# A change to a kernel

A Trainium2 kernel in Tile. Each change is traced through the code before it is run; then its result is given, and at the end why.

## The inputs

From the reference program:

~~~python
kernel_name = 'mk_perceiver_d2_seqx_r2_80a6e5'
~~~

The reference program's inputs, by name, type and shape:

~~~text
x: float32 [8, 64, 512]
ctx_1024: float32 [8, 1601, 512]
L0_xattn_Wq: float32 [512, 512]
L0_xattn_bq: float32 [512]
L0_xattn_Wk: float32 [512, 512]
L0_xattn_bk: float32 [512]
L0_xattn_Wv: float32 [512, 512]
L0_xattn_bv: float32 [512]
L0_xattn_Wo: float32 [512, 512]
L0_xattn_bo: float32 [512]
L0_attn_W_qkva: float32 [1536, 512]
L0_attn_gamma: float32 [512]
L0_ffn_router_w: float32 [512, 8]
L0_ffn_router_b: float32 [8]
L0_ffn_expert_w: float32 [8, 512, 512]
L0_ffn_expert_b: float32 [8, 512]
L1_xattn_Wk: float32 [512, 512]
L1_xattn_Wv: float32 [512, 512]
L1_xattn_bv: float32 [512]
L1_xattn_Wq: float32 [512, 512]
L1_xattn_bq: float32 [512]
L1_xattn_Wo: float32 [512, 512]
L1_xattn_bo: float32 [512]
L1_attn_Wq: float32 [512, 512]
L1_attn_bq: float32 [512]
L1_attn_Wl: float32 [512, 128]
L1_attn_bl: float32 [128]
L1_attn_Wk: float32 [128, 512]
L1_attn_bk: float32 [512]
L1_attn_Wv: float32 [128, 512]
L1_attn_bv: float32 [512]
L1_attn_Wo: float32 [512, 512]
L1_attn_bo: float32 [512]
L1_ffn_in_proj_w: float32 [1536, 512]
L1_ffn_in_proj_b: float32 [1536]
L1_ffn_out_proj_w: float32 [512, 512]
L1_ffn_out_proj_b: float32 [512]
L1_ffn_ln1_g: float32 [512]
L1_ffn_ln1_b: float32 [512]
L1_ffn_ln2_g: float32 [512]
L1_ffn_ln2_b: float32 [512]
L1_ffn_wg: float32 [512, 8]
L1_ffn_w1: float32 [8, 512, 2048]
L1_ffn_b1: float32 [8, 2048]
L1_ffn_w2: float32 [8, 2048, 512]
L1_ffn_b2: float32 [8, 512]
~~~

## The kernel

This version passes the check below. Parts that the changes do not touch are left out, as marked.

~~~python
from contextlib import ExitStack
import concourse.bass as bass
import concourse.tile as tile
from concourse import mybir
from concourse.bass import ts
from concourse.masks import make_identity
from concourse._compat import with_exitstack
F32 = mybir.dt.float32
AF = mybir.ActivationFunctionType
ALU = mybir.AluOpType
AX = mybir.AxisListType
PSUM = bass.MemoryType.PSUM
B, S, D = 8, 64, 512
NT = 4
# ... lines 15 to 20 stand in the diff
COLS = {}
_n = 0
for _name, _w in [
    ("L0_xattn_bq", 4), ("L0_xattn_bk", 4), ("L0_xattn_bv", 4), ("L0_attn_gamma", 4),
    ("L1_xattn_bq", 4), ("L1_xattn_bv", 4), ("L1_attn_bq", 4), ("L1_attn_bl", 1),
    ("L1_attn_bk", 4), ("L1_attn_bv", 4), ("L1_ffn_in_proj_b", 12), ("L1_ffn_b1", 128),
]:
    COLS[_name] = (_n, _n + _w)
    _n += _w
NCOLS = _n
ROWS = ["L0_xattn_bo", "L1_xattn_bo", "L1_attn_bo", "L1_attn_bv", "L1_ffn_out_proj_b",
        "L1_ffn_ln1_g", "L1_ffn_ln1_b", "L1_ffn_ln2_g", "L1_ffn_ln2_b"]
CMASK, CTRI, CONE, CIOTA, NCST = 0, 128, 256, 384, 896
@with_exitstack
def perceiver_kernel(ctx: ExitStack, tc: tile.TileContext, a: dict, out: bass.AP):
    nc = tc.nc
    const = ctx.enter_context(tc.tile_pool(name="const", bufs=1))
    small = ctx.enter_context(tc.tile_pool(name="small", bufs=4))
    pools = {}
    count = [0]
    def name(s):
        count[0] += 1
        return f"{s}_{count[0]}"
    def ps(tag, shape=(128, 512), bufs=None):
        n = name(tag)
        return pools["psum"].tile(list(shape), F32, tag=tag, name=n, bufs=bufs)
    def sm(shape, tag, bufs=None):
        return small.tile(list(shape), F32, tag=tag, name=name(tag), bufs=bufs)
    x = const.tile([128, NT, D], F32, tag="x", name="x")
    cols = const.tile([128, NCOLS], F32, tag="cols", name="cols")
    nc.sync.dma_start(cols, a["cols"])
    ident = const.tile([128, 128], F32, tag="ident", name="ident")
    make_identity(nc, ident)
    def col(nm, i=0):
        c = COLS[nm][0] + i
        return cols[:, c : c + 1]
    def load_w(pool, tag, src, bufs=None):
# ... lines 58 to 61 left out
    def load_row(pool, nm):
        r = pool.tile([128, D], F32, tag="row_" + nm, name=name("row_" + nm))
        nc.sync.dma_start(r, a["rows"][ROWS.index(nm)].partition_broadcast(128))
# ... lines 65 to 67 left out
    def rsqrt(dst, var):
        nc.gpsimd.tensor_scalar_add(dst, var, 1e-5)
        nc.gpsimd.tensor_tensor(dst, dst, half[:, 0:1], ALU.pow)
    def layer_norm(dst, src, g=None, b=None):
        st = sm([128, 6], "ln_st")
        nc.vector.bn_stats(st, src)
        mv = sm([128, 2], "ln_mv")
        nc.vector.bn_aggr(mv, st)
        rs = sm([128, 1], "ln_rs")
        rsqrt(rs, mv[:, 1:2])
        nc.vector.tensor_scalar(dst, src, mv[:, 0:1], rs, ALU.subtract, ALU.mult)
        if g is not None:
            nc.vector.tensor_mul(dst, dst, g)
            nc.vector.tensor_add(dst, dst, b)
    def transpose_rows(dst, src, scale=None, permute=False):
        for c in range(DC):
            p = ps("pt")
            for t in range(NT):
                nc.tensor.transpose(p[:, ts(t, 128)], src[:, t, ts(c, 128)], ident)
# ... lines 87 to 91 left out
            elif scale is not None:
                nc.vector.tensor_scalar_mul(dst[:, c, :], p, col(scale, c))
            elif c % 2:
                nc.scalar.copy(dst[:, c, :], p)
            else:
                nc.vector.tensor_copy(dst[:, c, :], p)
    def mm_T(p, w, off, xT):
        nk = xT.shape[1]
        for c in range(nk):
            nc.tensor.matmul(p, w[c][:, off : off + 128], xT[:, c, :], start=(c == 0), stop=(c == nk - 1))
    def linear_T(dst, w, xT, bias=None, boff=0, off0=0):
        for e in range(DC):
            p = ps("pp")
            mm_T(p, w, off0 + e * 128, xT)
            if bias is None:
# ... lines 107 to 109 left out
    def mm_rows(p, xT, t, w):
        nk = xT.shape[1]
        for c in range(nk):
            nc.tensor.matmul(p, xT[:, c, ts(t, 128)], w[c], start=(c == 0), stop=(c == nk - 1))
    def evac_max(s, c, n, p, mx, i):
        nc.vector.tensor_scalar(
            s[:, c : c + n], p[:, :n], 1.0, None, ALU.mult, ALU.max, accum_out=mx[:, i : i + 1]
        )
    def softmax_exp(s, mx, scale):
        m = sm([128, 1], "sx_m")
        nc.vector.reduce_max(m, mx, axis=AX.X)
        nm = sm([128, 1], "sx_nm")
        nc.vector.tensor_scalar_mul(nm, m, -scale)
        rs = sm([128, 1], "sx_rs")
        nc.scalar.activation(s, s, AF.Exp, bias=nm, scale=scale, accum_out=rs)
        rr = sm([128, 1], "sx_rr")
        nc.vector.reciprocal(rr, rs)
        return rr
    def transpose_probs(dst, s):
        for g in range(4):
            blocks = SB[4 * g : 4 * g + 4]
            p = ps("pt")
            for i, (s0, n) in enumerate(blocks):
                nc.tensor.transpose(p[:n, ts(i, 128)], s[:, s0 : s0 + n], ident)
# ... lines 134 to 136 left out
            if g % 2:
                nc.scalar.copy(o, p[:n, : k * 128])
            else:
                nc.vector.tensor_copy(o, p[:n, : k * 128])
    def small_softmax(v, groups, n, scale):
        m = sm([128, groups], "ss_m")
        nc.vector.reduce_max(m, v, axis=AX.X)
        nc.vector.tensor_sub(v, v, m.unsqueeze(2).to_broadcast([128, groups, n]))
        nc.scalar.activation(v, v, AF.Exp, scale=scale)
        r = sm([128, groups], "ss_r")
# ... lines 147 to 165 stand in the diff
    def transpose_small(dst, src):
        p = ps("pt")
        nc.tensor.transpose(p[:, :128], src.rearrange("p t e -> p (t e)"), ident)
        for t in range(NT):
            nc.vector.tensor_copy(dst[:, ts(t, 128)], p[32 * t : 32 * t + E, :128])
    def chunks(p):
        return p.rearrange("p (c t) -> p c t", c=DC)
    def scan_tile(t, w, tile_, bank):
        st = sm([128, 6], "ln_st")
        nc.vector.bn_stats(st, x[:, t, :])
        mv = sm([128, 2], "ln_mv")
        nc.vector.bn_aggr(mv, st)
        rs = sm([128, 1], "ln_rs")
        rsqrt(rs, mv[:, 1:2])
        nrm = sm([128, 1], "nrm", 2)
        nc.gpsimd.tensor_scalar(nrm, mv[:, 1:2], rs, rs, ALU.mult, ALU.mult)
        nc.gpsimd.tensor_scalar(nrm, nrm, float(D), 1e-24, ALU.mult, ALU.max)
        nc.gpsimd.tensor_tensor(nrm, nrm, half[:, 0:1], ALU.pow)
        nc.gpsimd.tensor_scalar(nrm, nrm, rs, float(D) ** 0.5, ALU.mult, ALU.mult)
        xn = tile_("xn")
        nc.vector.tensor_scalar(xn, x[:, t, :], mv[:, 0:1], nrm, ALU.subtract, ALU.mult)
        p = bank()
        for c in range(DC):
            nc.tensor.transpose(p[:, ts(c, 128)], xn[:, ts(c, 128)], ident)
        xnT = tile_("xnT")
        g0 = COLS["L0_attn_gamma"][0]
        nc.vector.tensor_mul(
            chunks(xnT), chunks(p), cols[:, g0 : g0 + DC].unsqueeze(2).to_broadcast([128, DC, 128])
        )
        def proj(i):
            p = bank()
            for e in range(DC):
                for c in range(DC):
                    nc.tensor.matmul(
                        p[:, ts(e, 128)], w[i][c][:, ts(e, 128)], xnT[:, ts(c, 128)], start=(c == 0), stop=(c == 3)
                    )
            return p
        g = tile_("g")
        nc.scalar.activation(g, proj(2), AF.Exp, scale=-1.0)
        nc.vector.tensor_scalar_add(g, g, 1.0)
        nc.vector.reciprocal(g, g)
        nc.gpsimd.memset(g.rearrange("p (s l) -> p s l", l=S)[:, :, 0:1], 0.0)
        y = tile_("y")
        nc.vector.tensor_tensor_scan(y, g, proj(1), 0.0, ALU.mult, ALU.add)
        nc.vector.tensor_mul(y, y, proj(0))
        p = bank()
# ... lines 212 to 217 stand in the diff
        kvp = st.enter_context(tc.tile_pool(name="kvp", bufs=4))
        scale = 32.0 ** -0.5
        pc = {}
        kT, kTt = {}, {}
        vU, vT = {}, {}
        tails = {}
        wk = xp.tile([128, DC, D], F32, tag="k", name="k")
        wv = xp.tile([128, DC, D], F32, tag="v", name="v")
        T = {nm: xp.tile([128, 4, 2, 256], F32, tag="T" + nm, name="T" + nm) for nm in "kv"}
        qT = xp.tile([128, DC, D], F32, tag="qT", name="qT")
# ... lines 228 to 230 left out
        def col2(nm, i):
            c = COLS[nm][0] + i
            return cols[:, c : c + 2]
        def piece():
            return kvp.tile([128, 2, 256], F32, tag="pc", name=name("pc"), bufs=11)
        def load_unit(b, u, between=None):
            A = {}
            for i, j in ((0, 0), (0, 1), (1, 0), (1, 1)):
                t = piece()
# ... lines 240 to 244 left out
                if between:
                    between.pop(0)()
            S = [piece() for _ in range(4)]
# ... lines 248 to 257 left out
        def load_kv(nm, w, j):
            nc.sync.dma_start(
                w[:, 2 * j : 2 * j + 2, :], a["L0_xattn_W" + nm][256 * j : 256 * j + 256].rearrange("(c p) e -> p c e", p=128)
            )
        def combine(nm, w):
            B_ = {(i, j): w[:, 2 * i : 2 * i + 2, ts(j, 256)] for i in range(2) for j in range(2)}
            t = T[nm]
# ... lines 265 to 268 left out
            W[nm] = (B_[0, 0], B_[1, 0], B_[1, 1], t[:, 3], t[:, 0], t[:, 1], t[:, 2])
        def winograd(mm, first, mid, put):
            s1 = first(mm(0))
            put(0, 0, mm(1), s1)
            u2 = mid(mm(5), s1, False)
            v5 = mid(mm(4), u2, True)
            put(0, 1, mm(2), v5)
            p7 = mm(6)
            put(1, 1, p7, v5)
            u3 = mid(p7, u2, False)
            put(1, 0, mm(3), u3)
        def temp():
            return kvp.tile([128, 512], F32, tag="tm", name=name("tm"), bufs=3)
        def project_k(b, u):
# ... lines 283 to 285 left out
            def mm(i):
                p = ps("pp", bufs=3)
                for e in range(2):
                    for d in range(2):
                        nc.tensor.matmul(
                            p[:, ts(e, 256)], Wk[i][:, d, ts(e, 128)], A[i][:, d, :], start=(d == 0), stop=(d == 1)
                        )
                return p
            def first(p):
# ... lines 295 to 300 left out
            def mid(p, s, more):
                t = temp()
                if more:
                    for e in range(2):
                        nc.vector.scalar_tensor_tensor(
                            t[:, ts(e, 256)], p[:, ts(e, 256)], dbk[:, e : e + 1], s[:, ts(e, 256)], ALU.add, ALU.add
# ... lines 307 to 316 left out
        def project_v(b, u):
# ... lines 318 to 321 left out
            def mm(i):
                p = ps("pp", bufs=3)
                for k in range(2):
                    for d in range(2):
                        nc.tensor.matmul(
                            p[:, ts(k, 256)], A[i][:, d, ts(k, 128)], Wv[i][:, d, :], start=(d == 0), stop=(d == 1)
                        )
                return p
            def first(p):
# ... lines 331 to 346 left out
                p = ps("pp", bufs=3)
# ... lines 348 to 358 left out
            p = ps("pp", bufs=3)
# ... lines 360 to 368 left out
        def scores(b, ec):
# ... lines 370 to 372 left out
                p = ps("psc", (128, 2, 512))
# ... lines 374 to 383 left out
            nm = sm([128, 2], "sx_nm")
            nc.vector.tensor_scalar_mul(nm, m, -scale)
            rs = sm([128, 2], "sx_rs")
# ... lines 387 to 393 left out
        def attend(b, ec, s, rs, pa, rq):
            for g in range(7):
# ... lines 396 to 398 left out
                p = ps("pt", (128, 2, 2, 128), 2)
# ... lines 400 to 408 left out
                for j in range(len(kts)):
                    k = 2 * g + j
                    for i in range(2):
                        nc.tensor.matmul(
                            pa[64 * i : 64 * i + 64, ec, :], values(b, k, 128 * ec + 64 * i),
                            pT[:n, j, i, :], start=(k == 0), stop=(k == 12),
                        )
            rr = sm([128, 2], "sx_rr")
            nc.vector.reciprocal(rr, rs)
# ... lines 418 to 423 left out
        def keep(b, pa, oU):
            for h in range(4):
                o = oU[32 * h : 32 * h + 32, :, ts(b % 2, 64)]
                v = pa[32 * h : 32 * h + 32, :, ts(h % 2, 64)]
                if h % 2:
                    nc.scalar.copy(o, v)
                else:
                    nc.vector.tensor_copy(o, v)
        def project_o(t, oU, rq):
            wo = []
            for e in range(DC):
                w = piece().rearrange("p a b -> p (a b)") if t < NT - 1 else last_wo[e]
                if t < NT - 1:
                    nc.sync.dma_start(w, a["L0_xattn_Wo"][ts(e, 128), :])
                wo.append(w)
            p = ps("pt", bufs=2)
            for e in range(DC):
                nc.tensor.transpose(p[:, ts(e, 128)], oU[:, e, :], ident)
            o = xq.tile([128, D], F32, tag="oX", name=name("o"), bufs=2)
            nc.vector.tensor_mul(
                o.rearrange("p (h d) -> p h d", h=16), p.rearrange("p (h d) -> p h d", h=16),
                rq.unsqueeze(2).to_broadcast([128, 16, 32]),
            )
            p = ps("pt", bufs=2)
            for e in range(DC):
                nc.tensor.transpose(p[:, ts(e, 128)], o[:, ts(e, 128)], ident)
            oT = xq.tile([128, DC, 128], F32, tag="oX", name=name("oT"), bufs=2)
            for e in range(DC):
                nc.vector.tensor_scalar_add(oT[:, e, :], p[:, ts(e, 128)], col("L0_xattn_bv", e))
            p = ps("pt", bufs=2)
# ... lines 454 to 456 left out
        with tc.tile_pool(name="qp", bufs=1) as qp:
            load_kv("k", wk, 0)
            load_unit(0, 0, [lambda: load_kv("k", wk, 1)] + 3 * [lambda: None])
# ... lines 460 to 462 left out
            wq = load_w(qp, "wq", a["L0_xattn_Wq"])
            load_unit(0, 1)
            bo = load_row(qp, "L0_xattn_bo")
# ... lines 466 to 468 left out
            xn = qp.tile([128, NT, D], F32, tag="xn", name="xn")
            xnT = qp.tile([128, DC, D], F32, tag="xnT", name="xnT")
            combine("k", wk)
# ... lines 472 to 475 left out
            for t in range(NT):
                layer_norm(xn[:, t, :], x[:, t, :])
                nc.gpsimd.tensor_add(x[:, t, :], x[:, t, :], bo)
            for c in range(DC):
                p = ps("pt", bufs=2)
                for t in range(NT):
                    nc.tensor.transpose(p[:, ts(t, 128)], xn[:, t, ts(c, 128)], ident)
                if c % 2:
                    nc.scalar.copy(xnT[:, c, :], p)
                else:
                    nc.vector.tensor_copy(xnT[:, c, :], p)
            for e in range(DC):
                p = ps("pt", bufs=2)
                mm_T(p, [wq[:, c, :] for c in range(DC)], e * 128, xnT)
                nc.scalar.activation(qT[:, e, :], p, AF.Identity, bias=col("L0_xattn_bq", e))
        xq = st.enter_context(tc.tile_pool(name="xq", bufs=1))
        queries(0)
        project_k(0, 1)
        tail_k(0)
        project_v(0, 1)
        load_unit(0, 2)
        project_k(0, 2)
        nxt = scores(0, 0)
        tail_v(0)
        project_v(0, 2)
        oU = rq = None
        last_wo, w_scan = [], [[], [], []]
        for b in range(B):
            if b == B - 1:
                for i in (2, 1, 0, 3):
                    for c in range(0, DC, 2):
                        if i in (1, 2):
                            w = [piece().rearrange("p a b -> p (a b)") for _ in range(2)]
                        else:
                            w = kvp.tile([128, 2, D], F32, tag="vU", name=name("wl"), bufs=10)
                            w = [w[:, 0, :], w[:, 1, :]]
                        for k in range(2):
# ... lines 513 to 518 stand in the diff
            more = b + 1 < B
            if more:
                queries(b + 1)
                load_unit(b + 1, 0)
            pa = ps("pa", (128, DC, 128))
            for ec in range(DC):
                cur = nxt
                if ec < 3:
# ... lines 527 to 539 left out
                        if b % 2:
                            load_tail((b + 1) // 2)
                            tail_k((b + 1) // 2)
                        tail_v(b + 1)
                        nxt = scores(b + 1, 0)
                attend(b, ec, *cur, pa, rq)
                if more and ec == 3:
                    project_v(b + 1, 2)
# ... lines 548 to 555 stand in the diff
    rings = [wp]
    def ring_tile():
        r = rings.pop(0)
        rings.append(r)
        return r.tile([128, 2, D], F32, tag="w", name=name("w"))
    def weights(src):
        w = []
        for j in range(2):
            t = ring_tile()
            nc.sync.dma_start(t, src[256 * j : 256 * j + 256, :].rearrange("(c p) e -> p c e", p=128))
            w += [t[:, 0, :], t[:, 1, :]]
# ... lines 567 to 630 stand in the diff
        nc.tensor.matmul(p, w, m, start=start, stop=stop)
        n = m.free_size()
        clock[0] += share * max(2 * 0.85 * n, 230.0)
    def flip(p, v):
        nc.tensor.transpose(p, v, ident)
        clock[0] += 137.0
    class Event:
        at = None
        def set(self, later=0.0):
            self.at = clock[0] + later
    def interleave(threads):
        live = [[0.0, depth, th] for depth, th in threads]
        def ready(r):
            if isinstance(r[0], Event):
                return 1e12 if r[0].at is None else r[0].at
# ... lines 646 to 656 left out
    def row(nm, pool=None, bufs=3):
        r = (pool or md).tile([128, D], F32, tag="row", name=name("row"), bufs=bufs)
        nc.sync.dma_start(r, a["rows"][ROWS.index(nm)].partition_broadcast(128))
        return r
    def t1(nm):
        return ml.tile([128, D], F32, tag="t1", name=name(nm), bufs=6)
    def t2(nm):
        return md.tile([128, D], F32, tag="t2", name=name(nm), bufs=14)
    def resident(nm, src):
        w = ml.tile([128, src.shape[0] // 128, src.shape[1]], F32, tag=nm, name=nm, bufs=1)
        nc.sync.dma_start(w, src.rearrange("(c p) e -> p c e", p=128))
        return w
    def proj_tile(p, w, xT):
        nk = len(w)
        for e in range(DC):
            for c in range(nk):
                mm(p[:, ts(e, 128)], w[c][:, ts(e, 128)], xT[:, ts(c, 128)], c == 0, c == nk - 1)
    def rows_tile(p, w, xT):
        for c in range(DC):
            mm(p, xT[:, ts(c, 128)], w[c], c == 0, c == 3)
    def add_cols(dst, p, nm, k=0):
        c0 = COLS[nm][0] + k
        nc.vector.tensor_add(
            chunks(dst), chunks(p), cols[:, c0 : c0 + DC].unsqueeze(2).to_broadcast([128, DC, 128])
        )
    def split(w):
        return [w[:, c, :] for c in range(w.shape[1])]
    def flip_tile(v):
        p = ps("pt")
        for c in range(DC):
            flip(p[:, ts(c, 128)], v[:, ts(c, 128)])
        return p
    COPY, NORM, SOFT, SMALL = 1000.0, 4300.0, 3500.0, 5400.0
    x_in = [Event() for _ in range(NT)]
    q_in = [Event() for _ in range(2)]
    s_in = [Event() for _ in range(NT)]
    x_mid = [Event() for _ in range(NT)]
# ... lines 694 to 717 stand in the diff
            xT1.append(big("xT1"))
            qT1.append(big("qT1"))
            qkT.append(big("qkT"))
        for t in (2 * h, 2 * h + 1):
            yield x_in[t]
            nc.scalar.copy(xT1[0][:, :, ts(t, 128)], chunks(flip_tile(xns[t])))
        yield COPY
        r = ts(h, 256)
        for src, w, dst in ((xT1[0], wq, qT1[0]), (qT1[0], wk, qkT[0])):
            for e2 in range(2):
                p = ps("pp")
                for e in (2 * e2, 2 * e2 + 1):
                    o = p[:, ts(e % 2, 256)]
                    for c in range(DC):
                        mm(o, w[c][:, ts(e, 128)], src[:, c, r], c == 0, c == 3)
                for e in (2 * e2, 2 * e2 + 1):
                    o = p[:, ts(e % 2, 256)]
                    if dst is qT1[0]:
# ... lines 736 to 738 left out
                yield 0.0
            yield COPY
        q_in[h].set()
    scale = 512.0 ** -0.5
    def scores1(bp):
        yield q_in[bp // 2]
        s = ml.tile([128, SK], F32, tag="s", name=name("s"))
        mx = sm([128, 4], "mx")
        for c, (c0, n) in enumerate(CH):
            if clock[0] < held[0]:
                yield held[0] - clock[0]
            p = ps("psc")
            if c < 3:
                kts = []
                for h in range(2):
                    k = []
                    for j in range(2):
# ... lines 756 to 759 left out
                        k += split(kt)
                    kts.append(k)
            else:
                kt = ml.tile([128, 2, DC, n], F32, tag="ct", name=name("ct"))
# ... lines 764 to 768 left out
            for d in range(DC):
                for h in range(2):
                    mm(
# ... lines 772 to 775 left out
            if c < 2:
                yield 0.0
        if bp == NT - 1:
            scored.set()
        probs1[bp] = s, softmax_exp(s, mx, scale)
        s_in[bp].set(SOFT)
# ... lines 782 to 785 left out
    def latent_weights():
        for n in ("Wv", "Wo"):
            w = big("w" + n)
            nc.sync.dma_start(w, a["L1_xattn_" + n].rearrange("(c p) e -> p c e", p=128))
            wvo.append(w)
        lw["q"] = resident("lwq", a["L1_attn_Wq"])
        lw["l"] = resident("wl", a["L1_attn_Wl"])
        lw["kv"] = ml.tile([128, 2, D], F32, tag="wkv", name="wkv", bufs=1)
# ... lines 794 to 796 left out
        lw["bo"], lw["bv"] = row("L1_attn_bo", ml), row("L1_attn_bv", ml)
    lw = {}
    def attend1(bp):
        yield s_in[bp]
# ... lines 801 to 803 left out
        acc = ps("pa")
# ... lines 805 to 821 left out
        def turn(c):
            blocks = SB[4 * c : 4 * c + 4]
            r = blocks[0][1]
            p = ps("pt")
            for i, (s0, _) in enumerate(blocks):
                flip(p[:r, ts(i, 128)], s[:, s0 : s0 + r])
            pT = t1("pT")
            w = len(blocks) * 128
            if c % 2:
                nc.scalar.copy(pT[:r, :w], p[:r, :w])
            else:
                nc.vector.tensor_copy(pT[:r, :w], p[:r, :w])
            return pT
# ... lines 835 to 855 left out
        p = ps("pp")
# ... lines 857 to 860 left out
        p = ps("pp")
# ... lines 862 to 867 left out
        nc.gpsimd.tensor_add(x[:, bp, :], x[:, bp, :], lw["bo"])
        x_mid[bp].set(COPY + NORM)
    def latent(t):
        yield x_mid[t]
        xn = xns[t]
        xnT = t2("xnT")
        nc.scalar.copy(xnT, flip_tile(xn))
        yield COPY
        p = ps("pp")
# ... lines 877 to 880 left out
        p = ps("pp")
# ... lines 882 to 884 left out
        p = ps("pp")
# ... lines 886 to 888 left out
        p = ps("pp")
# ... lines 890 to 893 left out
        banks = [ps("psc") for _ in range(2)]
# ... lines 895 to 903 left out
        for i in range(2):
# ... lines 905 to 911 left out
            rs = md.tile([128, 8], F32, tag="la_r", name=name("la_r"))
# ... lines 913 to 926 left out
        banks = [ps("pp") for _ in range(2)]
# ... lines 928 to 946 left out
        p = ps("pp")
# ... lines 948 to 951 left out
        if t == NT - 1:
            latents.close()
            rings.append(ctx.enter_context(tc.tile_pool(name="wp2", bufs=14, reuse_waits="tile")))
    mh = {}
    SPAN = [(0, 64), (64, 96), (96, 128)]
    def mha_turn():
        for t in range(NT):
# ... lines 959 to 971 left out
            if t:
                yield COPY
                x_t[t - 1].set()
    x_t = [Event() for _ in range(3)]
# ... lines 976 to 979 left out
    def mha():
        yield x_t[0]
        yield scored
        w = [weights(a["L1_ffn_in_proj_w"][:, ts(i, D)]) for i in range(3)]
        wo = weights(a["L1_ffn_out_proj_w"])
        dst = [big("qT")]
        for k, (c0, c1) in enumerate(SPAN):
            if k:
                yield x_t[k]
            for i in range(2):
                if k == 0 and i == 1:
                    yield crossed
                    dst.append(big("kT"))
                m = c1 - c0
                es = 1 if m < 64 else 2
                for e0 in range(0, DC, 4 // es):
                    p = ps("pp")
                    for e in range(e0, e0 + 4 // es):
                        o = p[:, ts(e - e0, 4 * m)].rearrange("p (g m) -> p g m", g=4)
                        for c in range(DC):
                            mm(o, w[i][c][:, ts(e, 128)], part(mh["x"][:, c, :], c0, c1), c == 0, c == 3)
                    b0 = COLS["L1_ffn_in_proj_b"][0] + 4 * i + e0
                    n = 4 // es
                    nc.vector.tensor_add(
                        dst[i][:, e0 : e0 + n, :].rearrange("p e (g m) -> p e g m", g=4)[:, :, :, c0:c1],
                        p.rearrange("p (e g m) -> p e g m", e=n, g=4),
                        cols[:, b0 : b0 + n].unsqueeze(2).unsqueeze(3).to_broadcast([128, n, 4, m]),
                    )
                    yield 0.0
        vr = []
        def value(g):
            p = ps("pp")
            for c in range(DC):
                mm(p, mh["x"][:, c, ts(g, 128)], w[2][c], c == 0, c == 3)
            v = t2("vr")
            nc.scalar.copy(v, p)
            vr.append(v)
        oT = big("oT")
        pbs = []
        def score(g):
            p = ps("psc")
            for h in range(4):
                mm(p[:, ts(h, 128)], dst[0][:, h, ts(g, 128)], dst[1][:, h, ts(g, 128)])
            pb = t2("pb")
            v = pb.rearrange("p (h k) -> p h k", h=4)
            nc.vector.tensor_add(v, p.rearrange("p (h k) -> p h k", h=4), mh["mask"].unsqueeze(1).to_broadcast([128, 4, 128]))
            m = md.tile([128, 8], F32, tag="la_m", name=name("la_m"))
            nc.vector.reduce_max(m[:, :4], v, axis=AX.X)
            nc.vector.tensor_sub(v, v, m[:, :4].unsqueeze(2).to_broadcast([128, 4, 128]))
            nc.scalar.activation(pb, pb, AF.Exp, scale=128.0 ** -0.5)
            rs = md.tile([128, 8], F32, tag="la_r", name=name("la_r"))
            nc.vector.reduce_sum(rs[:, :4], v, axis=AX.X)
            nc.vector.reciprocal(rs[:, :4], rs[:, :4])
            nc.gpsimd.tensor_mul(v, v, rs[:, :4].unsqueeze(2).to_broadcast([128, 4, 128]))
            pbs.append(pb)
        def turn(g):
            pT = t2("pT")
            nc.scalar.copy(pT, flip_tile(pbs[g]))
            return pT
        def weigh(g, pT):
            p = ps("pa")
            for h in range(4):
                mm(p[:, ts(h, 128)], vr[g][:, ts(h, 128)], pT[:, ts(h, 128)])
# ... lines 1043 to 1052 left out
        pT0 = turn(0)
        score(3)
        value(2)
        pT1 = turn(1)
        weigh(0, pT0)
        value(3)
        pT2 = turn(2)
        weigh(1, pT1)
        pT3 = turn(3)
# ... lines 1062 to 1068 stand in the diff
    mh["mask"] = md.tile([128, 128], F32, tag="mask", name="mask", bufs=1)
    nc.vector.tensor_copy(
        mh["mask"].rearrange("p (b c) -> p b c", c=16), m16.unsqueeze(1).to_broadcast([128, 8, 16])
    )
    mh["ob"], mh["g1"], mh["b1"] = [row("L1_ffn_" + n) for n in ("out_proj_b", "ln1_g", "ln1_b")]
    held_order = ctx.enter_context(tc.manual_schedule(engines={mybir.EngineType.PE}))
    interleave(
        [(t, latent(t)) for t in range(NT)]
        + [(t - 1.1, attend1(t)) for t in range(NT)]
# ... lines 1078 to 1084 stand in the diff
    def affine_norm(dst, src, g, b):
        st = sm([128, 6], "ln_st")
        nc.vector.bn_stats(st, src)
        mv = sm([128, 2], "ln_mv")
        nc.vector.bn_aggr(mv, st)
        rs = sm([128, 1], "ln_rs")
# ... lines 1091 to 1097 stand in the diff
    def out_rows(t):
        p = ps("pp")
        for c in range(DC):
            mm(p, mh["o"][:, c, ts(t, 128)], mh["wo"][c], c == 0, c == 3)
        nc.vector.tensor_add(y1[:, t, :], y1[:, t, :], p)
        affine_norm(y1[:, t, :], y1[:, t, :], mh["g1"], mh["b1"])
    def turn_rows(t):
        nc.scalar.copy(yT[:, :, ts(t, 128)], chunks(flip_tile(y1[:, t, :])))
    def logits(t):
        for c in range(DC):
            mm(plg[:, t, :], yT[:, c, ts(t, 128)], rw[:, c, :], c == 0, c == 3)
    for step in (
        (out_rows, 0), (out_rows, 1), (out_rows, 2), (turn_rows, 0), (out_rows, 3), (logits, 0), (turn_rows, 1),
        (logits, 1), (turn_rows, 2), (logits, 2), (turn_rows, 3), (logits, 3),
    ):
        step[0](step[1])
    tri, ones = cst[:, CTRI : CTRI + 128], cst[:, CONE : CONE + 128]
    lg = sm([128, NT, E], "lg", 1)
    nc.vector.tensor_copy(lg, plg)
    oh, gate, idx = route(lg, iota)
    p = ps("pa", (128, NT, E))
    for t in range(NT):
        mm(p[:, t:, :], tri if t == 0 else ones, oh[:, : NT - t, :] if t else oh, t == 0, t == NT - 1)
    plc = sm([128, NT, E], "plc", 1)
    nc.vector.tensor_mul(plc, oh, p)
    loc = sm([128, NT], "loc", 1)
    nc.vector.reduce_sum(loc, plc, axis=AX.X)
    over = sm([128, NT], "over", 1)
    nc.vector.tensor_scalar(over, loc, float(CAP), 1e4, ALU.is_ge, ALU.mult)
    slot = sm([128, NT], "slot", 1)
    nc.vector.tensor_scalar(slot, idx, float(E), float(CAP), ALU.add, ALU.mult)
    nc.vector.tensor_add(slot, slot, loc)
    nc.vector.tensor_add(slot, slot, over)
    xdT, dT = big("xdT"), big("dT")
    g2, b2 = [row("L1_ffn_" + n) for n in ("ln2_g", "ln2_b")]
    halves = [slice(0, 64), slice(64, 128)]
    disps, eb, hTs, yes = {}, {}, {}, {}
    def dispatch2(q):
        d = t2("disp")
        disps[q] = d
        for t in range(NT):
            nc.vector.tensor_scalar(d[:, ts(t, 128)], iota[:, ts(q, 128)], slot[:, t : t + 1], None, ALU.is_equal)
        p = ps("pp")
        for c in range(DC):
            for t in range(NT):
                mm(p[:, ts(c, 128)], y1[:, t, ts(c, 128)], d[:, ts(t, 128)], t == 0, t == 3)
        nc.vector.tensor_copy(xdT[:, :, ts(q, 128)], chunks(p))
        e = t2("eb")
        for h in range(2):
            nc.sync.dma_start(e[halves[h], :], a["L1_ffn_b2"][2 * q + h].partition_broadcast(64))
        eb[q] = e
    def places2(q):
        nc.scalar.copy(dT[:, q, :], flip_tile(disps[q]))
    def first2(q, j):
        ws = [weights(a["L1_ffn_w1"][2 * q + h, :, ts(j, D)]) for h in range(2)]
        if j == 0:
            hTs[q] = big("hT").rearrange("p c (f s) -> p (c f) s", s=128)
        p = ps("psc")
        for c in range(DC):
            for h in range(2):
                mm(p[halves[h], :], xdT[:, c, ts(2 * q + h, CAP)], ws[h][c], c == 0, c == 3, 0.5)
        hr = t2("hr")
        nc.scalar.copy(hr, p)
        hTs[q, j] = hr
    def turn2(q, j):
        k = COLS["L1_ffn_b1"][0] + 32 * q
        bias = cols[:, k : k + 32].rearrange("p (e f) -> p f e", e=2)
        p = flip_tile(hTs[q, j])
        nc.vector.tensor_add(
            hTs[q][:, 4 * j : 4 * j + 4, :].rearrange("p f (e s) -> p f e s", e=2),
            p.rearrange("p (f e s) -> p f e s", f=4, e=2),
            bias[:, 4 * j : 4 * j + 4, :].unsqueeze(3).to_broadcast([128, 4, 2, CAP]),
        )
    pys = {}
    def second2(q, j):
        if j == 0:
            pys[q] = ps("pa")
        ws = [weights(a["L1_ffn_w2"][2 * q + h, ts(j, D), :]) for h in range(2)]
        for f in range(4):
            for h in range(2):
                mm(pys[q][halves[h], :], hTs[q][:, 4 * j + f, halves[h]], ws[h][f], j + f == 0, j == 3 and f == 3, 0.5)
        if j == 3:
            ye = t2("ye")
            nc.vector.tensor_add(ye, pys[q], eb[q])
            yes[q] = ye
    def combine2(q, t):
        p = ps(("pp", "pt")[t % 2])
        mm(p, dT[:, q, ts(t, 128)], yes[q])
# ... lines 1186 to 1261 left out
~~~

## The check

Each version is built for the chip and then run in the instruction-level simulator with its race detector on. The run must end, and the outputs must be finite and agree with the reference within bounds. A version can fail by a data race, a semaphore race, a deadlock, NaN or inf, wrong values, a read of memory that it has not written, or a refusal by the build. The simulator fills memory that was never written with NaN and refuses most reads of bytes that still belong to an earlier tile. Tile gives a tile its slot at its first write; tiles of one tag take their slots in the order in which the code first writes them, while other ready work may be reordered; a deadlock over slots is found when the kernel is built.

## Change 1, to the kernel above

~~~diff
--- before.py
+++ after.py
@@ -15,6 +15,8 @@
 DC = 4
 SK = 1601
 E, FF, CAP = 8, 2048, 64
+WE = 6
+SLOTS = 11
 CH = [(0, 512), (512, 512), (1024, 512), (1536, 65)]
 KC = [(0, 384), (384, 384), (768, 384), (1152, 449)]
 SB = [(i * 128, min(128, SK - i * 128)) for i in range(13)]
@@ -147,19 +149,21 @@
         nc.vector.reduce_sum(r, v, axis=AX.X)
         nc.vector.reciprocal(r, r)
         nc.vector.tensor_mul(v, v, r.unsqueeze(2).to_broadcast([128, groups, n]))
-    def route(logits, iota, n=NT):
+    def route(logits, iota, n=NT, oh=None, gate=None):
         m = sm([128, n], "rt_m%d" % n, 1 if n == NT else 2)
         nc.vector.reduce_max(m, logits, axis=AX.X)
         d = sm([128, n, E], "rt_d%d" % n, 1 if n == NT else 2)
         nc.vector.tensor_sub(d, logits, m.unsqueeze(2).to_broadcast([128, n, E]))
-        oh = sm([128, n, E], "rt_oh%d" % n, 1 if n == NT else 2)
+        if oh is None:
+            oh = sm([128, n, E], "rt_oh%d" % n, 1)
         nc.vector.tensor_scalar(oh, d, 0.0, -float(E), ALU.is_equal, ALU.mult)
         nc.vector.tensor_add(oh, oh, iota[:, :E].unsqueeze(1).to_broadcast([128, n, E]))
         idx = sm([128, n], "rt_idx%d" % n, 1 if n == NT else 2)
         nc.vector.tensor_reduce(idx, oh, axis=AX.X, op=ALU.min)
         nc.vector.tensor_tensor(oh, oh, idx.unsqueeze(2).to_broadcast([128, n, E]), ALU.is_equal)
         nc.scalar.activation(d, d, AF.Exp)
-        gate = sm([128, n], "rt_g%d" % n, 1 if n == NT else 2)
+        if gate is None:
+            gate = sm([128, n], "rt_g%d" % n, 1)
         nc.vector.reduce_sum(gate, d, axis=AX.X)
         nc.vector.reciprocal(gate, gate)
         return oh, gate, idx
@@ -212,6 +216,12 @@
         for c in range(DC):
             nc.tensor.transpose(p[:, ts(c, 128)], y[:, ts(c, 128)], ident)
         nc.vector.tensor_add(x[:, t, :], x[:, t, :], p)
+    ohs, wgt = [sm([128, NT, E], nm, 1) for nm in ("ohs", "wgt0")]
+    gates = sm([128, NT], "gates", 1)
+    posi = small.tile([128, NT], mybir.dt.int32, tag="posi", name="posi", bufs=1)
+    wrow = small.tile([128, SLOTS], mybir.dt.int32, tag="wrow", name="wrow", bufs=1)
+    xsd, ysd = [tc.dram_tile((SLOTS * 128, D), F32, name=nm) for nm in ("xsd", "ysd")]
+    scatters = []
     with ExitStack() as st:
         pools["psum"] = st.enter_context(tc.tile_pool(name="psum0", bufs=1, space=PSUM))
         xp = st.enter_context(tc.tile_pool(name="xp", bufs=1))
@@ -513,6 +523,18 @@
                             src = a["L0_xattn_Wo"] if i == 3 else a["L0_attn_W_qkva"][:, ts(i, D)]
                             nc.sync.dma_start(w[k], src[ts(c + k, 128), :])
                         (last_wo if i == 3 else w_scan[i]).extend(w)
+                c3 = piece().rearrange("p a b -> p (a b)")
+                nc.sync.dma_start(c3[:, :384], a["cst"][:, CTRI : CTRI + 384])
+                tri0, ones0, iota0 = [c3[:, ts(i, 128)] for i in range(3)]
+                nc.vector.tensor_mul(c3[:, 384:], iota0, ident)
+                line = sm([128, 1], "sl_line", 1)
+                nc.vector.reduce_sum(line, c3[:, 384:], axis=AX.X)
+                steps = sm([128, NT], "sl_steps", 1)
+                nc.vector.tensor_scalar_mul(steps, iota0[:, :NT], 128.0)
+                rw0 = sm([128, DC, E], "rw0", 1)
+                nc.sync.dma_start(rw0, a["L0_ffn_router_w"].rearrange("(p c) e -> p c e", c=DC))
+                rb0 = sm([128, E], "rb0", 1)
+                nc.sync.dma_start(rb0, a["L0_ffn_router_b"].partition_broadcast(128))
             if b % 2 == 0:
                 oU = xq.tile([128, DC, 128], F32, tag="oX", name=name("oU"), bufs=2)
                 rq = sm([128, 16], "rq")
@@ -548,8 +570,81 @@
             keep(b, pa, oU)
             if b % 2:
                 project_o(b // 2, oU, rq)
+        def spare():
+            s = xq.tile([128, SK], F32, tag="s", name=name("sp"), bufs=4)
+            return [s[:, ts(i, 512)] for i in range(3)]
+        def route_tile(t, xr, xT, bank):
+            st_ = sm([128, 6], "ln_st")
+            nc.vector.bn_stats(st_, x[:, t, :])
+            mv = sm([128, 2], "ln_mv")
+            nc.vector.bn_aggr(mv, st_)
+            rs = sm([128, 1], "ln_rs")
+            rsqrt(rs, mv[:, 1:2])
+            nc.vector.tensor_scalar(
+                xr.rearrange("p (c q) -> p c q", c=DC), x[:, t, :].rearrange("p (q c) -> p c q", c=DC),
+                mv[:, 0:1], rs, ALU.subtract, ALU.mult,
+            )
+            p = bank()
+            for c in range(DC):
+                nc.tensor.transpose(p[:, ts(c, 128)], xr[:, ts(c, 128)], ident)
+            nc.scalar.copy(xT, p)
+            p = bank()
+            for c in range(DC):
+                nc.tensor.matmul(p[:, :E], xT[:, ts(c, 128)], rw0[:, c, :], start=(c == 0), stop=(c == 3))
+            lg = sm([128, 1, E], "lg0", 2)
+            nc.vector.tensor_add(lg[:, 0, :], p[:, :E], rb0)
+            route(lg, iota0, 1, ohs[:, t : t + 1, :], gates[:, t : t + 1])
+            nc.vector.tensor_scalar_mul(wgt[:, t, :], ohs[:, t, :], gates[:, t : t + 1])
+        first = spare() + spare()
+        turn = lambda: ps("pt", bufs=2)
+        scan_tile(NT - 1, w_scan, lambda nm: first.pop(0), turn)
+        xr = {NT - 1: first.pop(0)}
+        route_tile(NT - 1, xr[NT - 1], first.pop(0), turn)
+        kept, turned = spare(), spare()
         for t in range(NT - 1):
             scan_tile(t, w_scan, lambda nm: temp(), lambda: ps("pp", bufs=3))
+            xr[t] = kept[t]
+            route_tile(t, xr[t], turned[t], lambda: ps("pa"))
+        pl = ps("psc", (128, 2, 512))
+        rank, total = pl[:, 0, : NT * E].rearrange("p (t e) -> p t e", e=E), pl[:, 1, :E]
+        for t in range(NT):
+            nc.tensor.matmul(
+                rank[:, t:, :], tri0 if t == 0 else ones0, ohs[:, : NT - t, :] if t else ohs, start=(t == 0), stop=(t == NT - 1)
+            )
+        for t in range(NT):
+            nc.tensor.matmul(total, ones0, ohs[:, t, :], start=(t == 0), stop=(t == NT - 1))
+        work = xq.tile([128, D], F32, tag="oX", name="work", bufs=2)
+        full = work[:, : E * NT].rearrange("p (e k) -> p e k", e=E)
+        nc.vector.tensor_tensor(
+            full, total.unsqueeze(2).to_broadcast([128, E, NT]), steps.unsqueeze(1).to_broadcast([128, E, NT]), ALU.is_gt
+        )
+        used, upto = work[:, 32:40], work[:, 40:48]
+        nc.vector.reduce_sum(used, full, axis=AX.X)
+        nc.vector.tensor_tensor_scan(upto, ones0[:, :E], used, 0.0, ALU.mult, ALU.add)
+        nc.vector.tensor_sub(used, upto, used)
+        place = work[:, 64:96].rearrange("p (t e) -> p t e", e=E)
+        nc.vector.scalar_tensor_tensor(
+            place, used.unsqueeze(1).to_broadcast([128, NT, E]), 128.0, rank, ALU.mult, ALU.add
+        )
+        nc.vector.tensor_mul(place, place, ohs)
+        pos = work[:, 96 : 96 + NT]
+        nc.vector.reduce_sum(pos, place, axis=AX.X)
+        nc.vector.tensor_copy(posi, pos)
+        for t in range(NT):
+            scatters.append(
+                nc.gpsimd.indirect_dma_start(
+                    xsd, bass.IndirectOffsetOnAxis(ap=posi[:, t : t + 1], axis=0), xr[t], None
+                )
+            )
+        past = work[:, 128 : 128 + SLOTS * E].rearrange("p (s e) -> p s e", e=E)
+        nc.vector.tensor_tensor(
+            past, upto.unsqueeze(1).to_broadcast([128, SLOTS, E]), iota0[:, :SLOTS].unsqueeze(2).to_broadcast([128, SLOTS, E]),
+            ALU.is_le,
+        )
+        whose = work[:, 256 : 256 + SLOTS]
+        nc.vector.reduce_sum(whose, past, axis=AX.X)
+        nc.vector.tensor_scalar(whose, whose, float(E - 1), 128.0, ALU.min, ALU.mult)
+        nc.vector.tensor_scalar(wrow, whose, line, None, ALU.add)
     pools["psum"] = ctx.enter_context(tc.tile_pool(name="psum", bufs=2, space=PSUM, reuse_waits="tile"))
     act = ctx.enter_context(tc.tile_pool(name="act", bufs=4, reuse_waits="tile"))
     wp = ctx.enter_context(tc.tile_pool(name="wp", bufs=14, reuse_waits="tile"))
@@ -567,64 +662,18 @@
         return w
     def big(nm):
         return act.tile([128, 4, D], F32, tag="act", name=name(nm))
-    rw = act.tile([128, DC, E], F32, tag="rw", name="rw", bufs=2)
-    nc.sync.dma_start(rw, a["L0_ffn_router_w"].rearrange("(c p) e -> p c e", p=128))
+    rw = act.tile([128, DC, E], F32, tag="rw", name="rw", bufs=1)
     cst = act.tile([128, NCST], F32, tag="cst", name="cst", bufs=1)
     iota = cst[:, CIOTA : CIOTA + 512]
-    rb = act.tile([128, E], F32, tag="rb", name="rb", bufs=1)
-    nc.sync.dma_start(rb, a["L0_ffn_router_b"].partition_broadcast(128))
+    nc.sync.dma_start(cst, a["cst"])
     eb = act.tile([E, D], F32, tag="sq", name="eb", bufs=2)
     nc.sync.dma_start(eb, a["L0_ffn_expert_b"])
-    def router_logits(xT, w):
-        p = ps("pa", (128, NT, E))
-        for t in range(NT):
-            mm_rows(p[:, t, :], xT, t, [w[:, c, :] for c in range(DC)])
-        return p
-    xn = big("xn")
-    xnT = big("xnT")
-    wgt = sm([128, NT, E], "wgt0", 1)
     wgtT = act.tile([E, D], F32, tag="sq", name="wgtT", bufs=2)
-    def dispatch(t):
-        layer_norm(xn[:, t, :], x[:, t, :])
-        p = ps("pt")
-        for c in range(DC):
-            nc.tensor.transpose(p[:, ts(c, 128)], xn[:, t, ts(c, 128)], ident)
-        nc.scalar.copy(xnT[:, t, :], p)
-        p = ps("pa")
-        for c in range(DC):
-            nc.tensor.matmul(p[:, :E], xnT[:, t, ts(c, 128)], rw[:, c, :], start=(c == 0), stop=(c == 3))
-        lg = sm([128, 1, E], "lg0", 2)
-        nc.vector.tensor_add(lg[:, 0, :], p[:, :E], rb)
-        oh, gate, _ = route(lg, iota, 1)
-        nc.vector.tensor_scalar_mul(wgt[:, t, :], oh[:, 0, :], gate)
-        p = ps("pa")
-        nc.tensor.transpose(p[:E, :128], wgt[:, t, :], ident)
-        nc.vector.tensor_copy(wgtT[:, ts(t, 128)], p[:E, :128])
-        p = ps("psc")
-        nc.tensor.matmul(p, wgtT[:, ts(t, 128)], eb, start=True, stop=True)
-        nc.vector.tensor_add(x[:, t, :], x[:, t, :], p)
-    def expert(e, t, w, mm=nc.tensor.matmul):
-        p = ps("pp")
-        for c in range(DC):
-            mm(p, xnT[:, t, ts(c, 128)], w[c], start=(c == 0), stop=(c == 3))
-        nc.vector.scalar_tensor_tensor(x[:, t, :], p, wgt[:, t, e : e + 1], x[:, t, :], ALU.mult, ALU.add)
-    w0 = weights(a["L0_ffn_expert_w"][0])
-    nc.sync.dma_start(cst, a["cst"])
-    for t in range(NT - 1):
-        dispatch(t)
-    ws = [weights(a["L0_attn_W_qkva"][:, ts(i, D)]) for i in (2, 1, 0)][::-1]
-    ys = big("ys")
-    parts = [ys[:, i, :] for i in range(4)]
-    scan_tile(
-        NT - 1, ws, lambda nm: parts.pop(0), lambda: ps("psc")
-    )
-    for t in range(NT - 1):
-        expert(0, t, w0)
-    dispatch(NT - 1)
-    expert(0, NT - 1, w0)
     md = ctx.enter_context(tc.tile_pool(name="md", bufs=2, reuse_waits="tile"))
+    routed = ctx.enter_context(ExitStack())
+    we = routed.enter_context(tc.tile_pool(name="we", bufs=1, reuse_waits="tile"))
     latents = ctx.enter_context(ExitStack())
-    ml = latents.enter_context(tc.tile_pool(name="ml", bufs=2, reuse_waits="tile"))
+    ml = None
     xf = act.tile([128, NT, D], F32, tag="y1", name="xf", bufs=1)
     clock = [0.0]
     def mm(p, w, m, start=True, stop=True, share=1.0):
@@ -694,24 +743,69 @@
     x_out = [Event() for _ in range(NT)]
     xns, probs1 = {}, {}
     wq, wk = [], []
-    def last_experts():
-        for e in range(1, E - 2):
-            w = weights(a["L0_ffn_expert_w"][e])
-            for t in range(NT):
-                expert(e, t, w, mm)
-                yield 0.0
-        w = [weights(a["L0_ffn_expert_w"][e]) for e in (E - 2, E - 1)]
+    def slots():
+        bo = we.tile([128, D], F32, tag="bo", name="bo")
+        nc.sync.dma_start(bo, a["rows"][ROWS.index("L1_xattn_bo")].partition_broadcast(128))
+        for n in ("q", "k"):
+            (wq if n == "q" else wk).extend(weights(a["L1_xattn_W" + n]) if n == "k" else split(whole("L1_xattn_Wq")))
+        table = a["L0_ffn_expert_w"].rearrange("e (p c) d -> (e p) (c d)", c=DC)
+        ws, xs, xsT = {}, {}, {}
+        def fetch(s):
+            ws[s] = we.tile([128, DC * D], F32, tag="we", name=name("we"), bufs=WE)
+            nc.gpsimd.indirect_dma_start(
+                ws[s], None, table, bass.IndirectOffsetOnAxis(ap=wrow[:, s : s + 1], axis=0)
+            )
+        def rows(s):
+            xs[s] = t2("xs")
+            nc.scalar.dma_start(xs[s], xsd[ts(s, 128), :])
+        def turn(s):
+            xsT[s] = t2("xsT")
+            nc.scalar.copy(xsT[s], flip_tile(xs[s]))
+        for s in range(WE):
+            fetch(s)
+        for s in range(4):
+            rows(s)
+        for s in range(2):
+            turn(s)
+            yield 0.0
+        for s in range(SLOTS):
+            p = ps("pp")
+            for c in range(DC):
+                mm(p, xsT[s][:, ts(c, 128)], ws[s][:, ts(c, D)], c == 0, c == 3)
+            y = t2("ys")
+            nc.vector.tensor_copy(y, p)
+            nc.scalar.dma_start(ysd[ts(s, 128), :], y)
+            if s + WE < SLOTS:
+                fetch(s + WE)
+            if s + 4 < SLOTS:
+                rows(s + 4)
+            if s + 2 < SLOTS:
+                turn(s + 2)
+            if s < NT:
+                expert_bias(s)
+            yield 0.0
         for t in range(NT):
-            for i in range(2):
-                expert(E - 2 + i, t, w[i], mm)
+            g = t2("g")
+            nc.gpsimd.indirect_dma_start(g, None, ysd, bass.IndirectOffsetOnAxis(ap=posi[:, t : t + 1], axis=0))
+            nc.vector.scalar_tensor_tensor(x[:, t, :], g, gates[:, t : t + 1], x[:, t, :], ALU.mult, ALU.add)
             xns[t] = t2("xn")
             layer_norm(xns[t], x[:, t, :])
             nc.gpsimd.tensor_add(x[:, t, :], x[:, t, :], bo)
-            x_in[t].set(NORM)
-            if t == 0:
-                wq.extend(weights(a["L1_xattn_Wq"]))
-                wk.extend(weights(a["L1_xattn_Wk"]))
-            yield 0.0
+            x_in[t].set(6000.0 + NORM + t * COPY)
+        routed.close()
+        nonlocal ml
+        ml = latents.enter_context(tc.tile_pool(name="ml", bufs=2, reuse_waits="tile"))
+    def expert_bias(t):
+        p = ps("pa")
+        flip(p[:E, :128], wgt[:, t, :])
+        nc.vector.tensor_copy(wgtT[:, ts(t, 128)], p[:E, :128])
+        p = ps("psc")
+        mm(p, wgtT[:, ts(t, 128)], eb)
+        nc.vector.tensor_add(x[:, t, :], x[:, t, :], p)
+    def whole(nm):
+        w = big(nm)
+        nc.sync.dma_start(w, a[nm].rearrange("(c p) e -> p c e", p=128))
+        return w
     xT1, qT1, qkT = [], [], []
     def queries1(h):
         if h == 0:
@@ -1062,7 +1156,6 @@
         weigh(2, pT2)
         weigh(3, pT3)
         mh["o"], mh["wo"] = oT, wo
-    bo = row("L1_xattn_bo", ml)
     m16 = md.tile([128, 16], F32, tag="m16", name="m16", bufs=1)
     nc.vector.reduce_sum(m16, ident.rearrange("p (b c) -> p c b", c=16), axis=AX.X)
     nc.vector.tensor_scalar(m16, m16, -1.0, 1e30, ALU.add, ALU.mult)
@@ -1078,7 +1171,7 @@
         + [(t - 2.2, scores1(t)) for t in range(NT)]
         + [(-9, mha_turn())]
         + [(20 + h, queries1(h)) for h in range(2)]
-        + [(30, last_experts()), (40, mha())]
+        + [(30, slots()), (40, mha())]
     )
     rings[:] = [wp] * 6 + [rings[-1]] * 14 + [wp] * 8
     y1 = xf
@@ -1091,7 +1184,6 @@
         rsqrt(rs, mv[:, 1:2])
         nc.vector.scalar_tensor_tensor(src, src, mv[:, 0:1], g, ALU.subtract, ALU.mult)
         nc.vector.scalar_tensor_tensor(dst, src, rs, b, ALU.mult, ALU.add)
-    rw = act.tile([128, DC, E], F32, tag="rw", name="wg", bufs=2)
     nc.sync.dma_start(rw, a["L1_ffn_wg"].rearrange("(c p) e -> p c e", p=128))
     yT = big("yT")
     plg = ps("pa", (128, NT, E))
~~~

### Trace

1. Hunks in order.
- Constants `WE = 6`, `SLOTS = 11`.
- `route` takes optional `oh`, `gate`; default tags `rt_oh`, `rt_g` at bufs 1.
- New small tiles `ohs`, `gates`, int32 `posi`, `wrow` (`wgt0` is moved up); DRAM tiles `xsd`, `ysd` of (1408, 512); list `scatters`.
- At `b == B - 1`: one more `pc` piece `c3` (tri0, ones0, iota0), `line`, `steps`, `rw0`, `rb0`.
- After the batch loop: `spare` (tag `s`, bufs 4), `route_tile`, scan of tile 3, ranks in `psc`, `work` (tag `oX`), scatter into `xsd`, `wrow`.
- Old dispatch and expert code removed; `rw` bufs 1; pool `we` added; `ml = None`.
- `last_experts` becomes `slots`: weight gathers, `xsd` loads, `ysd` stores and gathers, `expert_bias`, `whole`.
- `bo = row(..., ml)` removed.
- `interleave` runs `slots()`.
- The second `rw` allocation is removed; the `wg` load goes to the first `rw`.

2. Slots of `pc` (bufs 11). At b = 7, `for i in (2, 1, 0, 3)`, `for c in range(0, DC, 2)`: i = 2 and i = 1 take 2 × 2 pieces each, 8 in all, live until the scans. `c3` is the ninth. Does `project_o(3)` need four more? No: `t < NT - 1` is false, so it uses `last_wo`. `more` is false at b = 7, so no printed `load_unit` follows. Nine of eleven slots are held, and earlier pieces are released by readers that do not depend on `c3`.

3. Constants in `c3`. `CTRI + 384 = 512`, so columns 128..511 of `cst` are loaded: tri, ones, and the first 128 columns of iota (CIOTA = 384). `c3[:, 384:]` is written by `tensor_mul(..., iota0, ident)` before `reduce_sum(line, ...)`; `line[p] = p`. `steps` = 0, 128, 256, 384.

4. Tag `s`. `first = spare() + spare()` gives six views: `scan_tile` pops `xn`, `xnT`, `g`, `y`; then `xr[3]` and `xT`. `kept` and `turned` are tiles three and four. Four tiles on four slots; 3 × 512 = 1536 ≤ 1601. The second and third tiles stay live until the scatters, which need no further `s` slot. The earlier `s` allocation in `scores` is left out.

5. PSUM in `psum0`. `pt` keeps bufs 2, `pa` is one bank of 512 columns as before, `psc` keeps `(128, 2, 512)`. `rank` lies in `pl[:, 0]`, `total` in `pl[:, 1]`: different banks, so the `start` of `total` does not clear the bits of `rank`. The t = 0 matmul writes all 32 `rank` columns. The `is_gt` and the `scalar_tensor_tensor` each take one PSUM input.

6. Layout. `xr[p, c*128+q] = x[p, 4q+c]`; `rw0[p, c]` is router row 4p+c; `table` row e*128+p, block c, is weight row 4p+c. All three agree on the contraction index.

7. Positions. `rank[:, j]` = tri·`ohs[j]` plus ones·`ohs[j-1..0]`. `used[e]` counts k with total > 128k, which is ceil(total/128). `upto` is its running sum; `used` becomes the first slot; `pos = 128*first + rank`. Can more than 11 slots be needed? The sum of the ceilings is at most (512 + 8·127)/128 < 12, so 11 suffices. The layer-1 code uses `loc >= CAP` as overflow, which matches a rank counted from 0; positions are then unique and below 1408. `work` ranges 0:32, 32:48, 64:96, 96:100, 128:216, 256:267 are each written before they are read. `whose` is capped at 7, so `wrow` ≤ 1023, inside the 1024 rows of `table`.

8. Who writes `xsd`? Only the four scatters `indirect_dma_start(xsd, ...posi[:, t : t + 1]..., xr[t], None)`, 128 rows each: 512 of 1408 rows. No memset or fill of `xsd` appears in the diff. The reader is `nc.scalar.dma_start(xs[s], xsd[ts(s, 128), :])` for s = 0..10, which covers all 1408 rows. So 896 rows are read that no instruction wrote, whatever the routing. With about 64 tokens per expert, s = 0 already holds about 64 unwritten rows, and s = 8, 9, 10 are wholly unwritten. This read is certain on every schedule.

9. Where do those rows go? Unwritten memory holds NaN. `xs[s]` receives NaN rows. `flip_tile(xs[s])` is a TensorE transpose; the Trainium skill, "TensorE: Matmul & The Clock Gate", describes it as a matmul in transpose mode with the identity as the other operand. If rows only move, NaN fills the columns of `xsT[s]` for the empty places. In `mm(p, xsT[s][:, ts(c, 128)], ws[s]...)` such a column gives one output partition, so NaN stays in the matching rows of `y` and `ysd`. `indirect_dma_start(g, None, ysd, ...posi...)` picks only the 512 scattered positions, which are clean. If the transpose were evaluated as a true product, NaN × 0 would spread to valid tokens; the Trainium skill does not say how NaN behaves there. In either case NaN passes through `xs`, PSUM `pt`, `xsT`, `pp`, `ys` and a store to `ysd`.

10. Ordering of DRAM accesses. `scatters` is filled and never used in the printed lines. The Trainium skill, "DMA: Bandwidth & Descriptors", states that only the completion semaphore orders a DMA after another. `xsd` and `ysd` come from `tc.dram_tile`, and each scatter names the whole `xsd`, so Tile's access history orders the four scatters and the loads after them. The gather names the whole `ysd` and follows all eleven stores.

11. Slots in `slots`. `we`: six fetches, then `fetch(s + 6)` after the matmuls of s; the reader precedes the reuse. Size 6 × 8 KiB + 2 KiB; `ml` opens only after `routed.close()`; the total cannot be formed from the printed lines. `t2` (14): four `xs`, two `xsT`, then at most three per trip, each released within a few trips; then four `g`, and the four `xn` stay, as before. `act` (4): `whole("L1_xattn_Wq")` holds one slot, `queries1` takes three, four in all; `xn`, `xnT`, `ys` are gone. `wvo` waits for `wq` and `xT1`, read last by `queries1(1)`, which waits on `x_in[2]`, `x_in[3]` only; the call site of `latent_weights` is left out.

12. `ml`. `x_in[t].set` and the reopening of `ml` run with no yield between them, and `scores1` waits on `q_in`, so `ml` exists at its first printed use. `latents.close()` comes after `routed.close()`. `bo`, `cst`, `rw` are each written before use.

13. Weighing. Arithmetic, banks and slots close. The one certain finding is step 8: loads of `xsd` rows never written, met at `rows(0)` before anything later. The simulator fills such memory with NaN and refuses most reads of bytes of an earlier tile, which a fresh DRAM tile does not hold, so the load itself likely runs and NaN appears in `xs`, then in the transpose, matmul and store. The outputs could stay clean by step 9, so a pass is possible, and a refusal at the read is the second candidate. The forecast is NaN met on the way.

Verdict before the run: it produces NaN or inf (chance of passing: 30 in 100).

### Result

The version produced NaN or inf.

~~~text
NonfiniteError: xsd_78 has 37888 nan elements, 57.8125%
~~~

## Trying a fix

Step 8 found it. The message's 37888 NaN elements are 74 rows of 512, or 57.8125% of one 128-row load: 54 rows were scattered there. `xsd` needs finite rows beneath its scatters; `ysd` needs none, because its eleven stores cover it.

~~~diff
--- before.py
+++ after.py
@@ -536,4 +536,8 @@
                 rb0 = sm([128, E], "rb0", 1)
                 nc.sync.dma_start(rb0, a["L0_ffn_router_b"].partition_broadcast(128))
+                blank = temp()
+                nc.gpsimd.memset(blank, 0.0)
+                for s in range(SLOTS):
+                    nc.sync.dma_start(xsd[ts(s, 128), :], blank)
             if b % 2 == 0:
                 oU = xq.tile([128, DC, 128], F32, tag="oX", name=name("oU"), bufs=2)
~~~

Eleven stores of zeros cover all 1408 rows, and the scatters, which name the whole `xsd`, must follow them; empty places then give zero rows in `ysd`. `blank` borrows a slot of tag `tm`, so no space is added, and its stores wait for nothing later. What remains open is code behind the first load: the `ysd` gathers, the order of the shared semaphores, and values. A pass is likelier than not. Chance of passing: 72 in 100.

The patched version passed the check.

The pass confirms the fill and that the gathers, semaphores and values behind it hold; the patched version was not run on a chip. It cures the fault: every row of `xsd` is defined before the scatters. The scatters now wait for eleven more stores, and `blank` holds a `tm` slot until those stores have read it. That such a slot comes free for `blank` rested in part on left-out lines, where earlier `tm` tiles are used.

## Why change 1 failed

The check states that unwritten memory holds NaN, and the message shows that NaN in the `xsd` operand stops the run; it names no output. The kernel before the change had no `xsd`.

What the empty rows would hold on a chip is not shown. The gather by `posi` skips their results; whether a NaN would spread in the TensorE transpose was not run. So wrong outputs on a chip without the fill are not shown.

The trace in hindsight. Step 8 decided it, by counting the rows written against the rows loaded.

Step 13 is false on where the run stops: "the load itself likely runs and NaN appears in `xs`". The message names `xsd`, with a share that fits one 128 × 512 slot, so the stop came at that load's source.

Step 8's "about 64 unwritten rows" was a guess about routing; the reported slot, which the message does not number, has 74. Its wholly unwritten slots 8 to 10 rest on the same guess.

The result settles step 13's doubts: no refusal as an unwritten read, no pass through clean outputs. Step 9's "`xs[s]` receives NaN rows" and "In either case NaN passes through `xs`" fall with it: the run ended at the load. Step 9's spread question stays open, since the patched version puts zeros in those rows. Steps 4 and 11 rested on left-out lines. The pass of the patched version agrees with steps 6, 7 and 10 on layout, positions and DRAM order, and shows no second fault.

To carry over. When a change scatters rows by index into a padded DRAM tile and loads it back in whole blocks, count the rows written against the rows loaded, and look for a fill: of the remainder before the load, or of the whole tile before the scatter.
